# A change to a kernel

A Trainium2 kernel in Tile. Each change is traced through the code before it is run; then its result is given, and at the end why.

## The inputs

From the reference program:

~~~python
kernel_name = 'mk_adaln_ffn_d1_seqx_r2_eb3615'
_drawn_inputs = setup_inputs
def setup_inputs(seed: int=0):
    np.random.seed(seed)
    _w = jnp.asarray
    def _rec_inputs():
        import jax
        import jax.numpy as jnp
        _rk = jax.random.key(seed)
        x = -0.0003929 + 0.9999 * jax.random.normal(jax.random.fold_in(_rk, 1), (4, 1024, 512), jnp.float32)
        _lenS = 1024 - jax.random.randint(jax.random.fold_in(_rk, 7), (4,), 0, max(1, 1024 // 4) + 1, jnp.int32)
        _lenS2 = 1024 - jax.random.randint(jax.random.fold_in(_rk, 8), (4,), 0, max(1, 1024 // 4) + 1, jnp.int32)
        itok_B_0_63 = jax.random.randint(jax.random.fold_in(_rk, 11), (4,), 0, 64, jnp.int32)
        return (x, itok_B_0_63)
    x, itok_B_0_63 = _rec_inputs()
    def _L0_cond_setup():
        import jax, jax.numpy as jnp
        import numpy as np
        NUM_CATEGORIES = 64
        INPUT_DIM = 512
        HIDDEN_DIM = 512
        B = 128
        S = 64
        key = jax.random.key(seed)
        kx, kc, kw = jax.random.split(key, 3)
        x = jax.random.normal(kx, (B, S, INPUT_DIM), dtype=jnp.float32)
        cat_ids = jax.random.randint(kc, (B,), 0, NUM_CATEGORIES, dtype=jnp.int32)
        W = 0.02 * jax.random.normal(kw, (NUM_CATEGORIES, INPUT_DIM, HIDDEN_DIM), dtype=jnp.float32)
        b = jnp.zeros((NUM_CATEGORIES, HIDDEN_DIM), dtype=jnp.float32)
        return {'x': x, 'cat_ids': cat_ids, 'W': W, 'b': b}
    _L0_cond_all = _L0_cond_setup()
    _L0_cond_in = {k: v for k, v in _L0_cond_all.items() if k in ('W', 'b')}
    del _L0_cond_all
    def _L0_ffn_setup():
        import math
        import jax, jax.numpy as jnp
        import numpy as np
        B, S, D, F, E = (8, 1024, 512, 2048, 8)
        CAPACITY_FACTOR = 1.0
        key = jax.random.key(seed)
        k1, k2, k3, k4 = jax.random.split(key, 4)
        x = jax.random.normal(k1, (B, S, D), dtype=jnp.float32)
        Wr = jax.random.normal(k2, (D, E), dtype=jnp.float32) * (1.0 / math.sqrt(D))
        W1 = jax.random.normal(k3, (E, D, F), dtype=jnp.float32) * (1.0 / math.sqrt(D))
        W2 = jax.random.normal(k4, (E, F, D), dtype=jnp.float32) * (1.0 / math.sqrt(F))
        return {'x': x, 'Wr': Wr, 'W1': W1, 'W2': W2}
    _L0_ffn_all = _L0_ffn_setup()
    _L0_ffn_in = {k: v for k, v in _L0_ffn_all.items() if k in ('Wr', 'W1', 'W2')}
    del _L0_ffn_all
    return {'x': x, 'itok_B_0_63': itok_B_0_63, 'L0_cond_W': _L0_cond_in['W'], 'L0_cond_b': _L0_cond_in['b'], 'L0_ffn_Wr': _L0_ffn_in['Wr'], 'L0_ffn_W1': _L0_ffn_in['W1'], 'L0_ffn_W2': _L0_ffn_in['W2']}
def setup_inputs(seed=0):
    import zlib
    import numpy as np
    out = dict(_drawn_inputs(seed))
    spreads = {'L0_cond_b': (0.0, 0.1)}
    factors = {}
    for name, (base, spread) in spreads.items():
        noise = np.random.default_rng([zlib.crc32(name.encode()), seed]).standard_normal(out[name].shape)
        drawn = base * np.exp(spread * noise) if base else spread * noise
        out[name] = jnp.asarray(drawn.astype(out[name].dtype))
    for name, factor in factors.items():
        out[name] = (out[name] * factor).astype(out[name].dtype)
    return out
~~~

## The kernel

This version passes the check below.

~~~python
from contextlib import ExitStack
import concourse.bass as bass
import concourse.tile as tile
from concourse import mybir
from concourse.masks import make_identity, make_upper_triangular
from concourse._compat import with_exitstack
F32 = mybir.dt.float32
I32 = mybir.dt.int32
AF = mybir.ActivationFunctionType
ALU = mybir.AluOpType
AX = mybir.AxisListType
PSUM = bass.MemoryType.PSUM
DRAM = bass.MemoryType.DRAM
P = 128
FAR = 8192.0
@with_exitstack
def kernel_body(
    ctx: ExitStack,
    tc: tile.TileContext,
    x: bass.AP,
    cat: bass.AP,
    cond_w: bass.AP,
    cond_b: bass.AP,
    wr: bass.AP,
    w1: bass.AP,
    w2: bass.AP,
    out: bass.AP,
):
    nc = tc.nc
    B, S, D = x.shape
    NCAT = cond_w.shape[0]
    E, _, F = w1.shape
    T = B * S
    CAP = -(-T // E)
    KC = D // P
    NT = T // P
    GT = S // P
    XT = 4
    CT = XT * P
    HT = CT // 2
    SC = CAP // P
    HK = KC // 2
    HC = SC // 2
    HD = D // 2
    HB = 2
    NG = F // (2 * HB * P)
    W1G = 3
    NS = E * SC
    Q = 32
    ROW = 2
    xf = x.rearrange("b s d -> (b s) d")
    of = out.rearrange("b s d -> (b s) d")
    const = ctx.enter_context(tc.tile_pool(name="const", bufs=1))
    dram = ctx.enter_context(tc.tile_pool(name="dram", bufs=1, space=DRAM))
    w1p = ctx.enter_context(tc.tile_pool(name="w1p", bufs=W1G))
    xg = ctx.enter_context(tc.tile_pool(name="xg", bufs=SC))
    def keep_warm(pool, n):
        ps = pool.tile([P, D], F32, tag="t", name="ps_idle")
        for _ in range(n):
            nc.tensor.matmul(ps, lhsT=idle[:, 0:P], rhs=idle, start=True, stop=True)
    latest = [None]
    def behind(f, *at):
        with tc.issue_after(latest[0].ins):
            f(*at)
    def unordered(group, ins):
        tc.declare_no_dep(ins.ins, group=group, reason="distinct rows")
        tc.add_to_no_dep_group(group, ins.ins)
    cat_sb = const.tile([1, B], I32, name="cat_sb")
    nc.sync.dma_start(out=cat_sb, in_=cat.unsqueeze(0))
    ident = const.tile([P, P], F32, name="ident")
    make_identity(nc, ident)
    idle = const.tile([P, D], F32, name="idle")
    nc.vector.memset(idle, 0.0)
    wr_sb = const.tile([P, KC, Q], F32, name="wr_sb")
    nc.vector.memset(wr_sb, 0.0)
    nc.scalar.dma_start(
        out=wr_sb[:, :, 0:E], in_=wr.rearrange("(kc p) e -> p kc e", p=P)
    )
    zeros = const.tile([P, T * ROW // P], F32, name="zeros")
    nc.vector.memset(zeros, 0.0)
    slots = dram.tile([T, ROW], F32, name="slots")
    nc.scalar.dma_start(out=slots.rearrange("(p s) r -> p (s r)", p=P), in_=zeros)
    before = const.tile([P, P], F32, name="before")
    make_upper_triangular(nc, before, diag=False)
    ones = const.tile([P, P], F32, name="ones")
    nc.gpsimd.memset(ones, 1.0)
    def counted(name, shape, pattern, base=0, per_partition=0):
        whole = const.tile(shape, I32, name=f"{name}_i")
        nc.gpsimd.iota(whole, pattern=pattern, base=base, channel_multiplier=per_partition)
        real = const.tile(shape, F32, name=name)
        nc.vector.tensor_copy(real, whole)
        return real
    near = counted("near", [P, NT], [[P, NT]], base=-int(FAR), per_partition=1)
    first = counted("first", [P, E], [[-1, E]], base=E)
    carry = const.tile([P, E], F32, name="carry")
    nc.vector.memset(carry, 0.0)
    wrc = [const.tile([P, KC, Q], F32, name=f"wrc_{b}") for b in range(B)]
    for t in wrc:
        nc.vector.memset(t, 0.0)
    xc_dram = dram.tile([T, D], F32, name="xc_dram")
    table = const.tile([P, E, SC, ROW], F32, name="table")
    src_row = const.tile([P, NS], I32, name="src_row")
    dst_row = const.tile([P, NS], I32, name="dst_row")
    BANK = {1: "x", 2: "z", 3: "y", 4: "x", 5: "y", 6: "x", 7: "x"}
    OPENS = (1, 2, 5)
    LAST = {"x": 4, "y": 3, "z": 2}
    banks = {}
    def bank(pool, key, k, shape, name, bufs):
        tag = BANK[k]
        if k in OPENS:
            at = "_".join(str(n) for n in key)
            banks[key, tag] = pool.tile(shape, F32, tag=tag, bufs=bufs, name=f"{name}{tag}_{at}")
        return banks[key, tag]
    def sums(eng, a11, a12, a21, a22, s1, s2, s4):
        eng.tensor_tensor(s1, a21, a22, ALU.add)
        eng.tensor_tensor(a21, a11, a21, ALU.subtract)
        eng.tensor_tensor(s2, s1, a11, ALU.subtract)
        eng.tensor_tensor(s4, a12, s2, ALU.subtract)
    def differences(eng, b11, b12, b21, b22, t1, t2, t4):
        eng.tensor_tensor(t1, b12, b11, ALU.subtract)
        eng.tensor_tensor(b12, b22, b12, ALU.subtract)
        eng.tensor_tensor(t2, b22, t1, ALU.subtract)
        eng.tensor_tensor(t4, b21, t2, ALU.subtract)
    w1s, w2s = {}, {}
    def load_w1(e, g):
        t = w1p.tile([P, 7, HK, HB * P], F32, tag="w1", name=f"w1_{e}_{g}")
        for half in range(2):
            f = half * F // 2 + g * HB * P
            nc.sync.dma_start(
                out=t[:, 2 * half : 2 * half + 2, :, :].rearrange("p a k f -> p (a k) f"),
                in_=w1[e, :, f : f + HB * P].rearrange("(k p) f -> p k f", p=P),
            )
        w1s[e, g] = t
    def sum_w1(e, g):
        sums(nc.vector, *(w1s[e, g][:, k, :, :] for k in range(7)))
    with (
        tc.tile_pool(name="xin", bufs=3) as xin,
        tc.tile_pool(name="cw", bufs=2) as cwp,
        tc.tile_pool(name="wt", bufs=1) as wtp,
        tc.tile_pool(name="xt", bufs=4) as xtp,
        tc.tile_pool(name="xs", bufs=2) as xsp,
        tc.tile_pool(name="rt", bufs=2) as rt,
        tc.tile_pool(name="parts", bufs=1) as parts,
        tc.tile_pool(name="xco", bufs=1) as xco,
        tc.tile_pool(name="ps_l", bufs=1, space=PSUM) as ps_l,
        tc.tile_pool(name="ps_t", bufs=2, space=PSUM) as ps_t,
        tc.tile_pool(name="ps_x", bufs=1, space=PSUM) as ps_x,
    ):
        cond, xrows, xT, xS, wT, logits, routed = {}, {}, {}, {}, {}, {}, {}
        def load_batch(b):
            n = nc.sync.value_load(cat_sb[0:1, b : b + 1], min_val=0, max_val=NCAT - 1)
            w = cwp.tile([P, KC, D], F32, tag="cw", bufs=3, name=f"cw_{b}")
            nc.sync.dma_start(
                out=w,
                in_=cond_w[bass.ds(n, 1), :, :].rearrange("o (kc p) h -> p (o kc) h", p=P),
            )
            bias = cwp.tile([P, D], F32, tag="cb", bufs=3, name=f"cb_{b}")
            nc.sync.dma_start(
                out=bias, in_=cond_b[bass.ds(n, 1), :].to_broadcast([P, D])
            )
            bias_t = cwp.tile([P, KC], F32, tag="cbt", bufs=3, name=f"cbt_{b}")
            nc.sync.dma_start(
                out=bias_t, in_=cond_b[bass.ds(n, 1), :].rearrange("o (kc p) -> p (o kc)", p=P)
            )
            b11, b12, b21, b22 = (
                w[:, i * HK : (i + 1) * HK, j * HD : (j + 1) * HD]
                for i in range(2)
                for j in range(2)
            )
            wd = cwp.tile([P, 4, HK, HD], F32, tag="wd", name=f"wd_{b}")
            t1, t2, t3, t4 = (wd[:, k, :, :] for k in range(4))
            later_sums[b] = (b11, b12, b21, b22, t1, t2, t3, t4)
            cond[b] = (w, bias, bias_t, {1: b11, 2: b21, 3: b22, 4: t4, 5: t1, 6: t2, 7: t3})
        later_sums = {}
        def sum_w(b):
            b11, b12, b21, b22, t1, t2, t3, t4 = later_sums.pop(b)
            nc.vector.tensor_tensor(t1, b12, b11, ALU.subtract)
            nc.vector.tensor_tensor(t2, b22, t1, ALU.subtract)
            nc.vector.tensor_tensor(t3, b22, b12, ALU.subtract)
            nc.vector.tensor_tensor(t4, b21, t2, ALU.subtract)
        def load_x(c):
            t = xin.tile([P, XT, D], F32, tag="x", name=f"x_{c}")
            nc.sync.dma_start(
                out=t,
                in_=xf[c * CT : (c + 1) * CT, :].rearrange("(j p) d -> p j d", p=P),
            )
            xrows[c] = t
        def transpose_x(b, i):
            c, j = b * 2 + i // XT, i % XT
            if j == 0:
                xT[c] = xtp.tile([P, KC, CT], F32, tag="xT", name=f"xT_{c}")
            ps = ps_t.tile([P, KC, P], F32, tag="t", name=f"ps_xT_{c}_{j}")
            for kc in range(KC):
                nc.tensor.transpose(ps[:, kc, :], xrows[c][:, j, kc * P : (kc + 1) * P], ident)
            nc.scalar.copy(xT[c][:, :, j * P : (j + 1) * P], ps)
            if j == XT - 1:
                a11, a12, a21, a22 = (
                    xT[c][:, k * HK : (k + 1) * HK, half * HT : (half + 1) * HT]
                    for half in range(2)
                    for k in range(2)
                )
                t = xsp.tile([P, 4, HK, HT], F32, tag="xs", name=f"xs_{c}")
                s1, s2, s3, s4 = (t[:, k, :, :] for k in range(4))
                nc.vector.tensor_tensor(s1, a21, a22, ALU.add)
                nc.vector.tensor_tensor(s2, s1, a11, ALU.subtract)
                nc.vector.tensor_tensor(s3, a11, a21, ALU.subtract)
                nc.vector.tensor_tensor(s4, a12, s2, ALU.subtract)
                xS[c] = {1: a11, 2: a12, 3: s4, 4: a22, 5: s1, 6: s2, 7: s3}
        def transpose_w(b, hc):
            if hc == 0:
                wT[b] = wtp.tile([P, KC, D], F32, tag="wT", name=f"wT_{b}")
            ps = ps_t.tile([P, KC, P], F32, tag="t", name=f"ps_wT_{b}_{hc}")
            for kc in range(KC):
                nc.tensor.transpose(
                    ps[:, kc, :], cond[b][0][:, kc, hc * P : (hc + 1) * P], ident
                )
            nc.scalar.copy(wT[b][:, hc, :].rearrange("p (k n) -> p k n", n=P), ps)
        sums_of = {}
        def through(b):
            ps = ps_l.tile([P, D], F32, tag="m", name=f"ps_wr_{b}")
            for hc in range(KC):
                nc.tensor.matmul(
                    ps[hc * Q : (hc + 1) * Q, :],
                    lhsT=wr_sb[:, hc, :],
                    rhs=wT[b][:, hc, :],
                    start=True,
                    stop=True,
                )
            part = parts.tile([P, D], F32, tag="part", bufs=2, name=f"part_w_{b}")
            nc.scalar.copy(part, ps)
            ps = ps_l.tile([P, 1], F32, tag="n", name=f"ps_off_{b}")
            for hc in range(KC):
                nc.tensor.matmul(
                    ps[hc * Q : (hc + 1) * Q, :],
                    lhsT=wr_sb[:, hc, :],
                    rhs=cond[b][2][:, hc : hc + 1],
                    start=True,
                    stop=True,
                )
            off = rt.tile([P, 1], F32, tag="off", name=f"off_{b}")
            nc.vector.tensor_copy(off, ps)
            sums_of[b] = (part, off)
        def summed(into, part, name):
            n = D // P
            ps = ps_l.tile([P, n, P], F32, tag="n", name=name)
            for j in range(n):
                nc.tensor.transpose(ps[:, j, :], part[:, j * P : (j + 1) * P], ident)
            nc.vector.tensor_reduce(
                into, ps.rearrange("p j (g q) -> p j q g", q=Q)[:, :, 0:E, :], AX.X, ALU.add
            )
        def through_summed(b):
            summed(wrc[b][:, :, 0:E], sums_of[b][0], f"ps_wrT_{b}")
        def router(b, half):
            c = b * 2 + half
            ps = ps_l.tile([P, CT], F32, tag="m", name=f"ps_lT_{c}")
            for kc in range(KC):
                nc.tensor.matmul(
                    ps[kc * Q : (kc + 1) * Q, :],
                    lhsT=wrc[b][:, kc, :],
                    rhs=xT[c][:, kc, :],
                    start=True,
                    stop=True,
                )
            part = parts.tile([P, CT], F32, tag="part", bufs=2, name=f"part_{c}")
            nc.scalar.activation(part, ps, AF.Identity, bias=sums_of[b][1])
            logits[c] = part
        def router_summed(b, half):
            if half == 0:
                logits[b, "all"] = rt.tile([P, GT, E], F32, tag="lg", name=f"lg_{b}")
            lg = logits[b, "all"]
            c = b * 2 + half
            summed(lg[:, half * XT : (half + 1) * XT, :], logits.pop(c), f"ps_l_{c}")
        def over_experts(ap):
            return ap.unsqueeze(2).to_broadcast([P, GT, E])
        def choose(b):
            lg = logits.pop((b, "all"))
            top = rt.tile([P, GT], F32, tag="top", name=f"top_{b}")
            nc.vector.tensor_reduce(top, lg, AX.X, ALU.max)
            won = rt.tile([P, GT, E], F32, tag="won", name=f"won_{b}")
            nc.vector.tensor_tensor(won, lg, over_experts(top), ALU.is_equal)
            nc.vector.tensor_tensor(
                won, won, first.unsqueeze(1).to_broadcast([P, GT, E]), ALU.mult
            )
            best = rt.tile([P, GT], F32, tag="best", name=f"best_{b}")
            nc.vector.tensor_reduce(best, won, AX.X, ALU.max)
            hot = rt.tile([P, GT, E], F32, tag="hot", name=f"hot_{b}")
            nc.vector.tensor_tensor(hot, won, over_experts(best), ALU.is_equal)
            past = rt.tile([P, GT, E], F32, tag="past", name=f"past_{b}")
            nc.vector.tensor_copy(past[:, 0, :], carry)
            for j in range(1, GT):
                nc.vector.tensor_tensor(
                    past[:, j, :], past[:, j - 1, :], hot[:, j - 1, :], ALU.add
                )
            nc.vector.tensor_tensor(carry, past[:, GT - 1, :], hot[:, GT - 1, :], ALU.add)
            ex = rt.tile([P, GT, E], F32, tag="ex", name=f"ex_{b}")
            nc.vector.tensor_tensor(ex, lg, over_experts(top), ALU.subtract)
            nc.scalar.activation(ex, ex, AF.Exp)
            total = rt.tile([P, GT], F32, tag="total", name=f"total_{b}")
            nc.vector.tensor_reduce(total, ex, AX.X, ALU.add)
            row = rt.tile([P, GT, ROW], F32, tag="row", bufs=B, name=f"row_{b}")
            nc.vector.reciprocal(row[:, :, 0], total)
            nc.vector.tensor_copy(row[:, :, 1], near[:, b * GT : (b + 1) * GT])
            routed[b] = (hot, past, best, row)
        def rank(b):
            hot, past, best, row = routed.pop(b)
            rk = ps_l.tile([P, GT, E], F32, tag="n", name=f"rk_{b}")
            nc.tensor.matmul(rk, lhsT=before, rhs=hot, start=True, stop=False)
            nc.tensor.matmul(rk, lhsT=ones, rhs=past, start=False, stop=True)
            own = rt.tile([P, GT, E], F32, tag="own", name=f"own_{b}")
            nc.vector.tensor_tensor(own, rk, hot, ALU.mult)
            r = rt.tile([P, GT], F32, tag="r", name=f"r_{b}")
            nc.vector.tensor_reduce(r, own, AX.X, ALU.add)
            over = rt.tile([P, GT], F32, tag="over", name=f"over_{b}")
            nc.vector.tensor_scalar(over, r, float(CAP), FAR, ALU.is_ge, ALU.mult)
            at = rt.tile([P, GT], F32, tag="at", name=f"at_{b}")
            nc.vector.scalar_tensor_tensor(at, best, -float(CAP), r, ALU.mult, ALU.add)
            dest = rt.tile([P, GT], I32, tag="dest", bufs=B, name=f"dest_{b}")
            nc.vector.scalar_tensor_tensor(dest, at, float(E * CAP), over, ALU.add, ALU.add)
            for j in range(GT):
                unordered(
                    "slots",
                    nc.gpsimd.indirect_dma_start(
                        out=slots,
                        out_offset=bass.IndirectOffsetOnAxis(ap=dest[:, j : j + 1], axis=0),
                        in_=row[:, j, :],
                        in_offset=None,
                        bounds_check=T - 1,
                        oob_is_err=False,
                    ),
                )
        def linear(b, g, k):
            key = ("lin", b, g)
            c = b * 2 + g
            ps = bank(ps_x, key, k, [P, 2, HD], "xc", bufs=2 if BANK[k] == "x" else 1)
            _, bias, _, right = cond[b]
            for j in range(2):
                for kc in range(HK):
                    nc.tensor.matmul(
                        ps[:, j, :],
                        lhsT=xS[c][k][:, kc, j * P : (j + 1) * P],
                        rhs=right[k][:, kc, :],
                        start=(k in OPENS and j == 0 and kc == 0),
                        stop=(k == LAST[BANK[k]] and j == 1 and kc == HK - 1),
                        skip_group_check=True,
                    )
            def plus_bias(into, half):
                nc.vector.tensor_tensor(
                    into,
                    ps,
                    bias[:, half * HD : (half + 1) * HD].unsqueeze(1).to_broadcast([P, 2, HD]),
                    ALU.add,
                )
            def block(i, j):
                return xco.tile([P, 2, HD], F32, tag=f"c{i}{j}", name=f"xc{i}{j}_{c}")
            def done(t, i, j):
                at = c * CT + i * HT
                nc.sync.dma_start(
                    out=xc_dram[at : at + HT, j * HD : (j + 1) * HD].rearrange(
                        "(j p) d -> p j d", p=P
                    ),
                    in_=t,
                )
            if k in (1, 6, 7):
                banks[key, k] = parts.tile([P, 2, HD], F32, tag=f"s{k}", name=f"s{k}_{b}_{g}")
                plus_bias(banks[key, k], 0 if k == 1 else 1)
            if k in (2, 3):
                t = block(0, int(k == 3))
                latest[0] = nc.vector.tensor_tensor(
                    t, ps, banks.pop((key, 1 if k == 2 else 6)), ALU.add
                )
                done(t, 0, int(k == 3))
            if k == 7:
                t = block(1, 1)
                nc.vector.tensor_tensor(t, banks[key, "y"], banks.pop((key, 7)), ALU.add)
                done(t, 1, 1)
            if k == 4:
                t = block(1, 0)
                plus_bias(t, 0)
                done(t, 1, 0)
        ORDER = (
            [(0, k) for k in (1, 2, 6, 5, 7)]
            + [(1, 1), (0, 4), (0, 3)]
            + [(1, k) for k in (6, 5, 7, 2, 4, 3)]
        )
        X, WT, WM, WS = transpose_x, transpose_w, through, through_summed
        R, RS = router, router_summed
        beside = {
            (0, 0): [(sum_w, 0), (WM, 0)],
            (0, 1): [(X, 0, 4), (X, 0, 5), (WS, 0)],
            (0, 2): [(X, 0, 6), (X, 0, 7), (R, 0, 0)],
            (0, 3): [(WT, 1, 0)],
            (0, 4): [(WT, 1, 1), (RS, 0, 0)],
            (0, 5): [(WT, 1, 2), (R, 0, 1)],
            (0, 6): [(WT, 1, 3)],
            (0, 7): [(X, 1, 0), (WM, 1), (RS, 0, 1), (choose, 0)],
            (0, 8): [(X, 1, 1), (behind, sum_w, 1)],
            (0, 9): [(X, 1, 2), (WS, 1)],
            (0, 10): [(X, 1, 3)],
            (0, 11): [(X, 1, 4), (R, 1, 0)],
            (0, 12): [(X, 1, 5), (rank, 0)],
            (0, 13): [(X, 1, 6), (X, 1, 7), (RS, 1, 0)],
            (1, 0): [(R, 1, 1), (WT, 2, 0)],
            (1, 1): [(WT, 2, 1)],
            (1, 2): [(RS, 1, 1), (choose, 1), (WT, 2, 2)],
            (1, 3): [(WT, 2, 3)],
            (1, 4): [(X, 2, 0), (WM, 2)],
            (1, 5): [(X, 2, 1), (rank, 1)],
            (1, 6): [(X, 2, 2), (WS, 2)],
            (1, 7): [(X, 2, 3)],
            (1, 8): [(X, 2, 4), (R, 2, 0)],
            (1, 9): [(X, 2, 5), (behind, sum_w, 2)],
            (1, 10): [(X, 2, 6), (RS, 2, 0)],
            (1, 11): [(X, 2, 7)],
            (1, 12): [(R, 2, 1), (WT, 3, 0)],
            (1, 13): [(WT, 3, 1)],
            (2, 0): [(WT, 3, 2), (RS, 2, 1), (choose, 2)],
            (2, 1): [(X, 3, 0), (WT, 3, 3)],
            (2, 2): [(X, 3, 1), (WM, 3)],
            (2, 3): [(X, 3, 2), (rank, 2)],
            (2, 4): [(X, 3, 3), (WS, 3)],
            (2, 5): [(X, 3, 4)],
            (2, 6): [(X, 3, 5), (R, 3, 0)],
            (2, 7): [(X, 3, 6)],
            (2, 8): [(X, 3, 7), (RS, 3, 0)],
            (2, 9): [(behind, sum_w, 3)],
            (2, 10): [(R, 3, 1)],
            (2, 12): [(RS, 3, 1), (choose, 3)],
            (2, 11): [(behind, sum_w1, 0, 0)],
            (3, 2): [(rank, 3)],
            (3, 4): [(behind, sum_w1, 0, 1)],
            (3, 7): [(behind, sum_w1, 0, 2)],
        }
        loads = {
            (0, 0): [(load_x, 3)],
            (0, 2): [(load_x, 4)],
            (0, 11): [(load_x, 5)],
            (1, 0): [(load_batch, 3), (load_x, 6)],
            (1, 5): [(load_w1, 0, 0)],
            (1, 8): [(load_x, 7)],
            (1, 12): [(load_w1, 0, 1)],
            (2, 3): [(load_w1, 0, 2)],
        }
        with tc.manual_schedule(engines={mybir.EngineType.PE, mybir.EngineType.SP}):
            load_x(0)
            load_batch(0)
            load_x(1)
            load_batch(1)
            load_x(2)
            load_batch(2)
            keep_warm(ps_t, 6)
            for i in range(XT):
                transpose_x(0, i)
            for hc in range(KC):
                transpose_w(0, hc)
            for b in range(B):
                for i, (g, k) in enumerate(ORDER):
                    linear(b, g, k)
                    for f, *at in loads.get((b, i), []) + beside.get((b, i), []):
                        f(*at)
            keep_warm(ps_t, 7)
        nc.scalar.dma_start(
            out=table.rearrange("p e c r -> p e (c r)"),
            in_=slots.rearrange("(e p c) r -> p e (c r)", e=E, c=SC),
        )
        token = table.rearrange("p e c r -> p (e c) r")[:, :, 1]
        nc.gpsimd.tensor_scalar(src_row, token, FAR, float(T - 1), ALU.add, ALU.min)
        nc.gpsimd.tensor_scalar(dst_row, token, FAR, None, ALU.add)
    xep = ctx.enter_context(tc.tile_pool(name="xep", bufs=1, reuse_waits="tile"))
    snap = ctx.enter_context(tc.tile_pool(name="snap", bufs=1, reuse_waits="tile"))
    xr = ctx.enter_context(tc.tile_pool(name="xr", bufs=SC, reuse_waits="tile"))
    rowp = ctx.enter_context(tc.tile_pool(name="rowp", bufs=2, reuse_waits="tile"))
    hp = ctx.enter_context(tc.tile_pool(name="hp", bufs=NG, reuse_waits="tile"))
    w2p = ctx.enter_context(tc.tile_pool(name="w2p", bufs=1, reuse_waits="tile"))
    ps_e = ctx.enter_context(tc.tile_pool(name="ps_e", bufs=2, space=PSUM, reuse_waits="tile"))
    ps_p = ctx.enter_context(tc.tile_pool(name="ps_p", bufs=2, space=PSUM, reuse_waits="tile"))
    rows, residual, xes, hs = {}, {}, {}, {}
    def load_w2(e):
        names = ("b11", "b12", "b21", "b22", "t1", "t2", "t4")
        t = {k: w2p.tile([P, NG * HB, D // 2], F32, tag=k, name=f"w2_{k}_{e}") for k in names}
        for k in ("b11", "b21", "b12", "b22"):
            i, j = int(k[1]) - 1, int(k[2]) - 1
            nc.sync.dma_start(
                out=t[k],
                in_=w2[
                    e, i * F // 2 : (i + 1) * F // 2, j * D // 2 : (j + 1) * D // 2
                ].rearrange("(m p) d -> p m d", p=P),
            )
        w2s[e] = t
    def sum_w2(e, part):
        m = slice(part * NG * HB // 2, (part + 1) * NG * HB // 2)
        names = ("b11", "b12", "b21", "b22", "t1", "t2", "t4")
        differences(nc.vector, *(w2s[e][k][:, m, :] for k in names))
    def gather(e, pool, source, into, at):
        for c in range(SC):
            n = e * SC + c
            into[n] = pool.tile([P, D], F32, tag="rows", name=f"rows_{n}")
            nc.gpsimd.indirect_dma_start(
                out=into[n],
                out_offset=None,
                in_=source,
                in_offset=bass.IndirectOffsetOnAxis(ap=at[:, c : c + 1], axis=0),
            )
    def fetch(e):
        at = rowp.tile([P, 2 * SC], I32, tag="at", name=f"at_{e}")
        n = min(2 * SC, NS - e * SC)
        nc.vector.tensor_copy(at[:, 0:n], src_row[:, e * SC : e * SC + n])
        gather(e, xr, xf, residual, at[:, 0:SC])
        if e + 1 < E:
            gather(e + 1, xg, xc_dram, rows, at[:, SC : 2 * SC])
    def transpose_rows(e, c):
        if c == 0:
            xes[e] = xep.tile([P, 7, HK, HC * P], F32, tag="xe", name=f"xe_{e}")
        t = xes[e]
        r = rows.pop(e * SC + c)
        ps = ps_e.tile([P, KC, P], F32, tag="t", name=f"ps_e_{e}_{c}")
        for kc in range(KC):
            nc.tensor.transpose(ps[:, kc, :], r[:, kc * P : (kc + 1) * P], ident)
        half, at = divmod(c, HC)
        nc.vector.tensor_copy(
            t[:, 2 * half : 2 * half + 2, :, at * P : (at + 1) * P].rearrange(
                "p b k n -> p (b k) n"
            ),
            ps,
        )
        if c == SC - 1:
            differences(nc.vector, *(t[:, k, :, :] for k in (0, 2, 1, 3, 4, 5, 6)))
    LEFT = {1: 0, 2: 1, 3: 6, 4: 3, 5: 4, 6: 5, 7: 2}
    RIGHT1 = {1: 0, 2: 1, 3: 3, 4: 6, 5: 4, 6: 5, 7: 2}
    RIGHT2 = {1: "b11", 2: "b21", 3: "b22", 4: "t4", 5: "t1", 6: "t2", 7: "b12"}
    def first_layer(e, g, k):
        key = (1, e, g)
        ps = bank(ps_p, key, k, [P, HB, HC * P], "h", bufs=2)
        for j in range(HB):
            for kc in range(HK):
                nc.tensor.matmul(
                    ps[:, j, :],
                    lhsT=w1s[e, g][:, LEFT[k], kc, j * P : (j + 1) * P],
                    rhs=xes[e][:, RIGHT1[k], kc, :],
                    start=(k in OPENS and j == 0 and kc == 0),
                    stop=(k == LAST[BANK[k]] and j == HB - 1 and kc == HK - 1),
                    skip_group_check=True,
                )
        if k == 1:
            hs[e, g] = hp.tile([P, 7, HB, HC * P], F32, tag="h", name=f"h_{e}_{g}")
        h = hs[e, g]
        if k in (1, 6, 7):
            banks[key, k] = snap.tile([P, HB, HC * P], F32, tag=f"s{k}", name=f"s{k}_{e}_{g}")
            nc.scalar.copy(banks[key, k], ps)
        def total(into, ps, part):
            latest[0] = nc.vector.tensor_tensor(into, ps, part, ALU.add)
            nc.scalar.activation(into, into, AF.Relu)
        if k == 2:
            total(h[:, 0, :, :], ps, banks.pop((key, 1)))
        if k == 7:
            total(h[:, 3, :, :], banks[key, "y"], banks.pop((key, 7)))
        if k == 4:
            nc.scalar.activation(h[:, 1, :, :], ps, AF.Relu)
        if k == 3:
            total(h[:, 2, :, :], ps, banks.pop((key, 6)))
            sums(nc.vector, *(h[:, i, :, :] for i in range(7)))
    def second_layer(e, k):
        key = (2, e)
        ps = bank(ps_p, key, k, [P, HC, HD], "y", bufs=2)
        def add(ps, half, at, part):
            n = e * SC + half * HC + at
            row = residual[n][:, part * HD : (part + 1) * HD]
            nc.vector.scalar_tensor_tensor(
                row, ps[:, at, :], table[:, e, half * HC + at, 0:1], row, ALU.mult, ALU.add
            )
        for at in range(HC):
            for m in range(NG * HB):
                nc.tensor.matmul(
                    ps[:, at, :],
                    lhsT=hs[e, m // HB][:, LEFT[k], m % HB, at * P : (at + 1) * P],
                    rhs=w2s[e][RIGHT2[k]][:, m, :],
                    start=(k in OPENS and at == 0 and m == 0),
                    stop=(k == LAST[BANK[k]] and at == HC - 1 and m == NG * HB - 1),
                    skip_group_check=True,
                )
            if k in (1, 2):
                add(ps, 0, at, 0)
            if k in (6, 3):
                add(ps, 0, at, 1)
            if k == 7:
                add(ps, 1, at, 1)
                add(banks[key, "y"], 1, at, 1)
            if k == 4:
                add(ps, 1, at, 0)
            if k in (3, 4):
                n = e * SC + (k == 4) * HC + at
                unordered(
                    "out",
                    nc.gpsimd.indirect_dma_start(
                        out=of,
                        out_offset=bass.IndirectOffsetOnAxis(ap=dst_row[:, n : n + 1], axis=0),
                        in_=residual.pop(n),
                        in_offset=None,
                        bounds_check=T - 1,
                        oob_is_err=False,
                    )
                )
    with tc.manual_schedule(engines={mybir.EngineType.SP}):
        gather(0, xg, xc_dram, rows, src_row)
        for c in range(SC):
            transpose_rows(0, c)
        for e in range(E):
            for g in range(NG):
                first_layer(e, g, 1)
                first_layer(e, g, 2)
                if g > 0:
                    first_layer(e, g - 1, 4)
                    first_layer(e, g - 1, 3)
                    ahead = e * NG + g - 1 + W1G
                    if ahead < E * NG:
                        load_w1(*divmod(ahead, NG))
                    if ahead > W1G and ahead <= E * NG:
                        behind(sum_w1, *divmod(ahead - 1, NG))
                if g >= 2:
                    behind(sum_w2, e, g - 2)
                if g == 1:
                    behind(fetch, e)
                if e == 0 and g > 0:
                    if g == 1:
                        load_w2(0)
                    q = slice((g - 1) * T // (NG - 1) // P * P, g * T // (NG - 1) // P * P)
                    nc.sync.dma_start(out=of[q, :], in_=xf[q, :])
                first_layer(e, g, 6)
                first_layer(e, g, 5)
                first_layer(e, g, 7)
            second_layer(e, 1)
            first_layer(e, NG - 1, 4)
            first_layer(e, NG - 1, 3)
            if (e + 1) * NG - 1 + W1G < E * NG:
                load_w1(e + 1, W1G - 1)
            if e + 1 < E:
                behind(sum_w1, e + 1, W1G - 2)
            for c, k in enumerate((2, 6, 5, 7)):
                second_layer(e, k)
                if e + 1 < E:
                    transpose_rows(e + 1, c)
            second_layer(e, 3)
            second_layer(e, 4)
            if e + 1 < E:
                load_w2(e + 1)
_INS = ["x", "itok_B_0_63", "L0_cond_W", "L0_cond_b", "L0_ffn_Wr", "L0_ffn_W1", "L0_ffn_W2"]
_OUTS = [((4, 1024, 512), "float32")]
def kernel(**inputs):
    import numpy as _np
    import concourse.bacc as _bacc
    import concourse.tile as _tile
    from concourse import mybir as _mybir
    from concourse.bass_utils import run_bass_kernel_spmd as _run
    nc = _bacc.Bacc("TRN2", target_bir_lowering=False, num_devices=1)
    arrays, args = {}, []
    for name in _INS:
        a = _np.ascontiguousarray(inputs[name])
        arrays[f"in_{name}_dram"] = a
        args.append(
            nc.dram_tensor(
                f"in_{name}_dram", a.shape, _mybir.dt.from_np(a.dtype), kind="ExternalInput"
            ).ap()
        )
    for i, (shape, dtype) in enumerate(_OUTS):
        dt = _mybir.dt.from_np(_np.dtype(dtype))
        args.append(nc.dram_tensor(f"out_{i}_dram", shape, dt, kind="ExternalOutput").ap())
    with _tile.TileContext(nc) as tc:
        kernel_body(tc, *args)
    r = _run(nc, [arrays], core_ids=[0])
    return r.results[0]["out_0_dram"]
~~~

## The check

Each version is built for the chip and then run in the instruction-level simulator with its race detector on. The run must end, and the outputs must be finite and agree with the reference within bounds. A version can fail by a data race, a semaphore race, a deadlock, NaN or inf, wrong values, a read of memory that it has not written, or a refusal by the build. The simulator fills memory that was never written with NaN and refuses most reads of bytes that still belong to an earlier tile. Tile gives a tile its slot at its first write; tiles of one tag take their slots in the order in which the code first writes them, while other ready work may be reordered; a deadlock over slots is found when the kernel is built.

## Change 1, to the kernel above

~~~diff
--- before.py
+++ after.py
@@ -97,8 +97,8 @@
     wrc = [const.tile([P, KC, Q], F32, name=f"wrc_{b}") for b in range(B)]
     for t in wrc:
         nc.vector.memset(t, 0.0)
-    xc_dram = dram.tile([T, D], F32, name="xc_dram")
-    table = const.tile([P, E, SC, ROW], F32, name="table")
+    xc_dram = [dram.tile([T, HD], F32, name=f"xc{j}_dram") for j in range(2)]
+    table = const.tile([P, SC, E, ROW], F32, name="table")
     src_row = const.tile([P, NS], I32, name="src_row")
     dst_row = const.tile([P, NS], I32, name="dst_row")
     BANK = {1: "x", 2: "z", 3: "y", 4: "x", 5: "y", 6: "x", 7: "x"}
@@ -141,7 +141,6 @@
         tc.tile_pool(name="xs", bufs=2) as xsp,
         tc.tile_pool(name="rt", bufs=2) as rt,
         tc.tile_pool(name="parts", bufs=1) as parts,
-        tc.tile_pool(name="xco", bufs=1) as xco,
         tc.tile_pool(name="ps_l", bufs=1, space=PSUM) as ps_l,
         tc.tile_pool(name="ps_t", bufs=2, space=PSUM) as ps_t,
         tc.tile_pool(name="ps_x", bufs=1, space=PSUM) as ps_x,
@@ -313,9 +312,9 @@
             over = rt.tile([P, GT], F32, tag="over", name=f"over_{b}")
             nc.vector.tensor_scalar(over, r, float(CAP), FAR, ALU.is_ge, ALU.mult)
             at = rt.tile([P, GT], F32, tag="at", name=f"at_{b}")
-            nc.vector.scalar_tensor_tensor(at, best, -float(CAP), r, ALU.mult, ALU.add)
+            nc.vector.scalar_tensor_tensor(at, r, float(E), best, ALU.mult, ALU.subtract)
             dest = rt.tile([P, GT], I32, tag="dest", bufs=B, name=f"dest_{b}")
-            nc.vector.scalar_tensor_tensor(dest, at, float(E * CAP), over, ALU.add, ALU.add)
+            nc.vector.scalar_tensor_tensor(dest, at, float(E), over, ALU.add, ALU.add)
             for j in range(GT):
                 unordered(
                     "slots",
@@ -331,7 +330,11 @@
         def linear(b, g, k):
             key = ("lin", b, g)
             c = b * 2 + g
-            ps = bank(ps_x, key, k, [P, 2, HD], "xc", bufs=2 if BANK[k] == "x" else 1)
+            if (b, g, k) == (B - 1, 1, 5):
+                banks[key, "y"] = ps_l.tile([P, 2, HD], F32, tag="m", name="xcy_last")
+                ps = banks[key, "y"]
+            else:
+                ps = bank(ps_x, key, k, [P, 2, HD], "xc", bufs=2 if BANK[k] == "x" else 1)
             _, bias, _, right = cond[b]
             for j in range(2):
                 for kc in range(HK):
@@ -350,31 +353,27 @@
                     bias[:, half * HD : (half + 1) * HD].unsqueeze(1).to_broadcast([P, 2, HD]),
                     ALU.add,
                 )
-            def block(i, j):
-                return xco.tile([P, 2, HD], F32, tag=f"c{i}{j}", name=f"xc{i}{j}_{c}")
             def done(t, i, j):
                 at = c * CT + i * HT
                 nc.sync.dma_start(
-                    out=xc_dram[at : at + HT, j * HD : (j + 1) * HD].rearrange(
-                        "(j p) d -> p j d", p=P
-                    ),
+                    out=xc_dram[j][at : at + HT, :].rearrange("(j p) d -> p j d", p=P),
                     in_=t,
                 )
             if k in (1, 6, 7):
-                banks[key, k] = parts.tile([P, 2, HD], F32, tag=f"s{k}", name=f"s{k}_{b}_{g}")
+                banks[key, k] = parts.tile(
+                    [P, 2, HD], F32, tag=f"s{k}", bufs=2, name=f"s{k}_{b}_{g}"
+                )
                 plus_bias(banks[key, k], 0 if k == 1 else 1)
             if k in (2, 3):
-                t = block(0, int(k == 3))
-                latest[0] = nc.vector.tensor_tensor(
-                    t, ps, banks.pop((key, 1 if k == 2 else 6)), ALU.add
-                )
+                t = banks.pop((key, 1 if k == 2 else 6))
+                latest[0] = nc.vector.tensor_tensor(t, ps, t, ALU.add)
                 done(t, 0, int(k == 3))
-            if k == 7:
-                t = block(1, 1)
-                nc.vector.tensor_tensor(t, banks[key, "y"], banks.pop((key, 7)), ALU.add)
+            if k == (7 if b < B - 1 else 5):
+                t = banks.pop((key, 7))
+                nc.vector.tensor_tensor(t, banks[key, "y"], t, ALU.add)
                 done(t, 1, 1)
             if k == 4:
-                t = block(1, 0)
+                t = parts.tile([P, 2, HD], F32, tag="c", bufs=2, name=f"xc10_{c}")
                 plus_bias(t, 0)
                 done(t, 1, 0)
         ORDER = (
@@ -382,6 +381,10 @@
             + [(1, 1), (0, 4), (0, 3)]
             + [(1, k) for k in (6, 5, 7, 2, 4, 3)]
         )
+        ORDERS = [ORDER] * (B - 1) + [
+            [(g, k) for g in range(2) for k in (1, 2, 6, 7, 4)]
+            + [(g, k) for k in (5, 3) for g in range(2)]
+        ]
         X, WT, WM, WS = transpose_x, transpose_w, through, through_summed
         R, RS = router, router_summed
         beside = {
@@ -420,15 +423,14 @@
             (2, 4): [(X, 3, 3), (WS, 3)],
             (2, 5): [(X, 3, 4)],
             (2, 6): [(X, 3, 5), (R, 3, 0)],
-            (2, 7): [(X, 3, 6)],
-            (2, 8): [(X, 3, 7), (RS, 3, 0)],
+            (2, 7): [(X, 3, 6), (X, 3, 7)],
+            (2, 8): [(R, 3, 1), (RS, 3, 0)],
             (2, 9): [(behind, sum_w, 3)],
-            (2, 10): [(R, 3, 1)],
-            (2, 12): [(RS, 3, 1), (choose, 3)],
+            (2, 10): [(RS, 3, 1), (choose, 3)],
             (2, 11): [(behind, sum_w1, 0, 0)],
-            (3, 2): [(rank, 3)],
-            (3, 4): [(behind, sum_w1, 0, 1)],
-            (3, 7): [(behind, sum_w1, 0, 2)],
+            (3, 0): [(rank, 3)],
+            (3, 5): [(behind, sum_w1, 0, 1)],
+            (3, 9): [(behind, sum_w1, 0, 2)],
         }
         loads = {
             (0, 0): [(load_x, 3)],
@@ -453,18 +455,20 @@
             for hc in range(KC):
                 transpose_w(0, hc)
             for b in range(B):
-                for i, (g, k) in enumerate(ORDER):
+                for i, (g, k) in enumerate(ORDERS[b]):
                     linear(b, g, k)
                     for f, *at in loads.get((b, i), []) + beside.get((b, i), []):
                         f(*at)
-            keep_warm(ps_t, 7)
+            keep_warm(ps_t, 2)
         nc.scalar.dma_start(
-            out=table.rearrange("p e c r -> p e (c r)"),
-            in_=slots.rearrange("(e p c) r -> p e (c r)", e=E, c=SC),
+            out=table.rearrange("p c e r -> p (c e r)"),
+            in_=slots.rearrange("(p s) r -> p (s r)", p=P),
         )
-        token = table.rearrange("p e c r -> p (e c) r")[:, :, 1]
-        nc.gpsimd.tensor_scalar(src_row, token, FAR, float(T - 1), ALU.add, ALU.min)
-        nc.gpsimd.tensor_scalar(dst_row, token, FAR, None, ALU.add)
+        token = table[:, :, :, 1].rearrange("p c e -> p e c")
+        for row, *ops in ((src_row, float(T - 1), ALU.add, ALU.min), (dst_row, None, ALU.add)):
+            nc.gpsimd.tensor_scalar(
+                row.rearrange("p (e c) -> p e c", c=SC), token, FAR, *ops
+            )
     xep = ctx.enter_context(tc.tile_pool(name="xep", bufs=1, reuse_waits="tile"))
     snap = ctx.enter_context(tc.tile_pool(name="snap", bufs=1, reuse_waits="tile"))
     xr = ctx.enter_context(tc.tile_pool(name="xr", bufs=SC, reuse_waits="tile"))
@@ -490,40 +494,52 @@
         m = slice(part * NG * HB // 2, (part + 1) * NG * HB // 2)
         names = ("b11", "b12", "b21", "b22", "t1", "t2", "t4")
         differences(nc.vector, *(w2s[e][k][:, m, :] for k in names))
-    def gather(e, pool, source, into, at):
-        for c in range(SC):
-            n = e * SC + c
-            into[n] = pool.tile([P, D], F32, tag="rows", name=f"rows_{n}")
-            nc.gpsimd.indirect_dma_start(
-                out=into[n],
-                out_offset=None,
-                in_=source,
-                in_offset=bass.IndirectOffsetOnAxis(ap=at[:, c : c + 1], axis=0),
-            )
+    def gather(e, pool, sources, into, at):
+        n = D // len(sources)
+        for j, source in enumerate(sources):
+            for c in range(SC):
+                if j == 0:
+                    into[e * SC + c] = pool.tile(
+                        [P, D], F32, tag="rows", name=f"rows_{e * SC + c}"
+                    )
+                nc.gpsimd.indirect_dma_start(
+                    out=into[e * SC + c][:, j * n : (j + 1) * n],
+                    out_offset=None,
+                    in_=source,
+                    in_offset=bass.IndirectOffsetOnAxis(ap=at[:, c : c + 1], axis=0),
+                )
     def fetch(e):
         at = rowp.tile([P, 2 * SC], I32, tag="at", name=f"at_{e}")
         n = min(2 * SC, NS - e * SC)
         nc.vector.tensor_copy(at[:, 0:n], src_row[:, e * SC : e * SC + n])
-        gather(e, xr, xf, residual, at[:, 0:SC])
+        gather(e, xr, [xf], residual, at[:, 0:SC])
         if e + 1 < E:
             gather(e + 1, xg, xc_dram, rows, at[:, SC : 2 * SC])
-    def transpose_rows(e, c):
-        if c == 0:
+    def transpose_rows(e, c, parts=range(2)):
+        if e not in xes:
             xes[e] = xep.tile([P, 7, HK, HC * P], F32, tag="xe", name=f"xe_{e}")
         t = xes[e]
-        r = rows.pop(e * SC + c)
-        ps = ps_e.tile([P, KC, P], F32, tag="t", name=f"ps_e_{e}_{c}")
-        for kc in range(KC):
-            nc.tensor.transpose(ps[:, kc, :], r[:, kc * P : (kc + 1) * P], ident)
+        r = rows[e * SC + c]
         half, at = divmod(c, HC)
+        n = len(parts)
+        lo = parts[0] * HK
+        ps = ps_e.tile([P, KC, P], F32, tag="t", name=f"ps_e_{e}_{c}_{lo}")
+        for kc in range(n * HK):
+            nc.tensor.transpose(ps[:, kc, :], r[:, (lo + kc) * P : (lo + kc + 1) * P], ident)
         nc.vector.tensor_copy(
-            t[:, 2 * half : 2 * half + 2, :, at * P : (at + 1) * P].rearrange(
-                "p b k n -> p (b k) n"
-            ),
-            ps,
+            t[
+                :, 2 * half + parts[0] : 2 * half + parts[0] + n, :, at * P : (at + 1) * P
+            ].rearrange("p b k n -> p (b k) n"),
+            ps[:, 0 : n * HK, :],
         )
         if c == SC - 1:
-            differences(nc.vector, *(t[:, k, :, :] for k in (0, 2, 1, 3, 4, 5, 6)))
+            b11, b21, b12, b22, t1, t2, t4 = (t[:, k, :, :] for k in range(7))
+            if 0 in parts:
+                nc.vector.tensor_tensor(t1, b12, b11, ALU.subtract)
+            if 1 in parts:
+                nc.vector.tensor_tensor(t2, b22, t1, ALU.subtract)
+                nc.vector.tensor_tensor(b12, b22, b12, ALU.subtract)
+                nc.vector.tensor_tensor(t4, b21, t2, ALU.subtract)
     LEFT = {1: 0, 2: 1, 3: 6, 4: 3, 5: 4, 6: 5, 7: 2}
     RIGHT1 = {1: 0, 2: 1, 3: 3, 4: 6, 5: 4, 6: 5, 7: 2}
     RIGHT2 = {1: "b11", 2: "b21", 3: "b22", 4: "t4", 5: "t1", 6: "t2", 7: "b12"}
@@ -565,7 +581,7 @@
             n = e * SC + half * HC + at
             row = residual[n][:, part * HD : (part + 1) * HD]
             nc.vector.scalar_tensor_tensor(
-                row, ps[:, at, :], table[:, e, half * HC + at, 0:1], row, ALU.mult, ALU.add
+                row, ps[:, at, :], table[:, half * HC + at, e, 0:1], row, ALU.mult, ALU.add
             )
         for at in range(HC):
             for m in range(NG * HB):
@@ -599,31 +615,42 @@
                         oob_is_err=False,
                     )
                 )
-    with tc.manual_schedule(engines={mybir.EngineType.SP}):
+    def between(e, g):
+        if g > 0:
+            first_layer(e, g - 1, 4)
+            first_layer(e, g - 1, 3)
+            ahead = e * NG + g - 1 + W1G
+            if ahead < E * NG:
+                load_w1(*divmod(ahead, NG))
+            if ahead > W1G and ahead <= E * NG:
+                behind(sum_w1, *divmod(ahead - 1, NG))
+        if g >= 2:
+            behind(sum_w2, e, g - 2)
+        if g == 1:
+            behind(fetch, e)
+        if e == 0 and g > 0:
+            if g == 1:
+                load_w2(0)
+            q = slice((g - 1) * T // (NG - 1) // P * P, g * T // (NG - 1) // P * P)
+            nc.sync.dma_start(out=of[q, :], in_=xf[q, :])
+    with tc.manual_schedule(engines={mybir.EngineType.PE, mybir.EngineType.SP}):
         gather(0, xg, xc_dram, rows, src_row)
-        for c in range(SC):
-            transpose_rows(0, c)
+        for k, part in ((1, [0]), (5, [0]), (2, [1])):
+            for c in range(SC):
+                transpose_rows(0, c, part)
+                if (k, c) in ((1, HC - 1), (5, SC - 1), (2, HC - 1)):
+                    for g in range(2):
+                        first_layer(0, g, k)
         for e in range(E):
             for g in range(NG):
+                if e == 0 and g < 2:
+                    first_layer(e, g, 6)
+                    first_layer(e, g, 7)
+                    between(e, g)
+                    continue
                 first_layer(e, g, 1)
                 first_layer(e, g, 2)
-                if g > 0:
-                    first_layer(e, g - 1, 4)
-                    first_layer(e, g - 1, 3)
-                    ahead = e * NG + g - 1 + W1G
-                    if ahead < E * NG:
-                        load_w1(*divmod(ahead, NG))
-                    if ahead > W1G and ahead <= E * NG:
-                        behind(sum_w1, *divmod(ahead - 1, NG))
-                if g >= 2:
-                    behind(sum_w2, e, g - 2)
-                if g == 1:
-                    behind(fetch, e)
-                if e == 0 and g > 0:
-                    if g == 1:
-                        load_w2(0)
-                    q = slice((g - 1) * T // (NG - 1) // P * P, g * T // (NG - 1) // P * P)
-                    nc.sync.dma_start(out=of[q, :], in_=xf[q, :])
+                between(e, g)
                 first_layer(e, g, 6)
                 first_layer(e, g, 5)
                 first_layer(e, g, 7)
~~~

### Trace

1. The hunks in order.
 - `xc_dram` becomes two DRAM tiles [4096, 256]; `table` becomes [P, SC, E, ROW].
 - Pool `xco` goes.
 - `dest` is recomputed.
 - `linear`: the last y bank comes from `ps_l` tag `m`; tags s1, s6, s7 get two slots; a new tag `c` has two; sums go in place.
 - `ORDERS` gives batch 3 its own order; `beside` moves.
 - The `table` load and the two row computations are reshaped.
 - `gather` takes a list of sources; `transpose_rows` takes `parts`.
 - `second_layer` reindexes `table`.
 - The expert phase has a new opening for e=0, `between`, and PE joins SP in `manual_schedule`.

2. Sizes: D=512, KC=4, HK=2, HD=256, E=8, CAP=512, SC=4, HC=2, NG=2048/512=4, T=4096. `HD` is bound before `xc_dram` uses it.

3. Is the new slot number consistent? `best` is E−e, so `at` = 8r−8+e and `dest` = 8r+e (+8192 when r ≥ 512). The largest kept value is 8·511+7 = 4095, and dropped ones exceed `bounds_check=T - 1`. The load gives partition p rows 32p to 32p+31, and 32p+8c+e is r=4p+c, expert e. That is `table[p, c, e]`, and the old "(e p c)" layout also had r=4p+c. `token` viewed as p e c matches `src_row` as p (e c), and the unpacked `*ops` restore the old arguments. `table[:, half * HC + at, e, 0:1]` agrees. Closed.

4. Does SBUF still fit in the first phase? Bytes per partition:
 - const 7296, w1p 43008, xg 8192, xin 24576;
 - cw 24576+6144+96+16384 = 47200, wt 8192, xt 32768, xs 16384;
 - rt about 3904;
 - parts 4096 + 3·2·2048 + 2·2048 = 20480.

 The total is 212000. The Trainium skill's SBUF page leaves 224−16, about 208 KiB. It fits by about 800 bytes. PSUM: ps_l 2, ps_t 2, ps_x 2+1+1, eight banks.

5. Does batch 3's order hold up? It is (0: 1,2,6,7,4), (1: 1,2,6,7,4), then 5 for both, then 3 for both. s6 and s7 of both groups are alive together, and `bufs=2` covers that. y of g=0 lives in ps_x's only y slot until (0,3); y of g=1 takes tag `m`, whose last user, `R 3,1`, ran at (2,8). `k == (7 if b < B - 1 else 5)` reads y only after product 5 and pops s7 stored at 7. C22 is M5 plus the snapshot, as before. The in-place adds overwrite a snapshot that nobody else reads. `rank 3` at (3,0) follows `choose 3` at (2,10), which follows `RS 3,1`. Closed.

6. `gather(0, xg, xc_dram, ...)`: with two sources n=256, and each half of a row is fetched from its own tensor; with `[xf]` n=512. `at` is a 1-column slice each time. All four rows get both halves before the transposes of part 1. Closed.

7. `transpose_rows(0, c, part)`. The loop `for k, part in ((1, [0]), (5, [0]), (2, [1]))` runs c=0..3 for each entry, so part 0 is transposed twice. Does the repeat spoil anything? The second pass rewrites b11, b12 and t1 with equal values, before `b12` is turned into b22−b12 in pass 2. Product 1 reads index 0 after c=1; product 5 reads t1 (index 4) after c=3; product 2 reads index 1 after c=1 of part 1. t2, the new b12 and t4 follow at c=3 of that pass. Wasteful, but right in value.

8. PSUM in the expert phase: x, y, z have two slots each, and g=0, 1 take both of each. Product 7 reads `banks[key, "y"]` opened by 5. x_0 and y_0 close at `first_layer(0, 0, 4)` and `(0, 0, 3)`, before g=2 opens x. No bank is short.

9. Now the snapshots: `snap = ctx.enter_context(tc.tile_pool(name="snap", bufs=1, reuse_waits="tile"))` is unchanged, with tags s1, s6, s7 of one slot each. For s1: product 1 of g=0 and g=1 run before product 2. The copy into s1_0_1 needs s1_0_0 freed by `total(h[:, 0, :, :], ps, banks.pop((key, 1)))` of g=0. That needs only product 2 of g=0. On PE, the matmuls after product 1 of g=1 are transposes, 5, 5, 2; none touches x_0_1. So 2 of g=0 runs, s1 is freed, and s1_0_1 is copied before product 6 of g=1 wants the bank. This one resolves.

10. Does s6 resolve the same way? s6_g is written at product 6 and last read at product 3, `total(h[:, 2, :, :], ps, banks.pop((key, 6)))`. The old order put 4 and 3 of g−1 before 6 of g, so one slot was enough. The new lines are:
 `first_layer(e, g, 6)`, `first_layer(e, g, 7)`, `between(e, g)`.
 For g=0, `between` does nothing, since `if g > 0` fails. The PE order is therefore 6(g0), 7(g0), 6(g1), 7(g1), 4(g0), 3(g0).

11. Following it by hand: 6(g0) fills x_0_0 and ACT copies it to s6_0_0, taking the only s6 slot. 7(g0) runs; s7_0_0 is copied and freed by its total. 6(g1) runs into x_0_1. The ACT copy into s6_0_1 then wants the s6 slot, still held by s6_0_0 until the total of 3(g0). 7(g1) accumulates into the same x_0_1 bank that the s6_0_1 copy must read first, so it waits for that copy. 3(g0) is behind 7(g1) on PE.

12. Can anything break the ring? Reordering PE could, by pulling 4(g0) and 3(g0) ahead. But the block is now `tc.manual_schedule(engines={mybir.EngineType.PE, mybir.EngineType.SP})`, so PE keeps the written order. The Trainium skill's TensorE page also has matmuls in program order on the chip, only weight loads being pulled ahead. No other reader frees s6_0_0, and `bufs` for it is not overridden in `snap.tile(...)`. The cycle is: copy s6_0_1 → release of s6_0_0 → matmul 3(g0) → matmul 7(g1) → copy s6_0_1.

13. Later groups use the old relative order: for g=2, `between(0, 2)` issues 4 and 3 of g=1 before 6(g2). Only the e=0, g=1 trip is affected, but it always occurs.

14. Weighing: addresses, space, values and first-phase slots close. The s6 cycle is certain on every schedule that keeps the PE order, and it concerns slots, so the build should meet it before any simulation. The forecast is a deadlock over tag s6, found when the kernel is built.

Verdict before the run: it deadlocks (chance of passing: 4 in 100).

### Result

The version deadlocked.

~~~text
DeadlockException: Deadlock detected!
Tile w1_0_3_1628 (needed by I-1629, InstDMACopy from kernel.py::129) is waiting for a slot of tag 'w1' of pool 'w1p' (bufs=3); all of that tag's slots are held by w1_0_0_770, w1_0_1_935, w1_0_2_1061.
Tile s6_0_1_1603 (needed by I-1604, InstTensorCopy from kernel.py::564) is waiting for a slot of tag 's6' of pool 'snap' (bufs=1); all of that tag's slots are held by s6_0_0_1589.
If the tiles on a line above must be live at the same time, raise bufs= for their tag or give some of them another tag.
  line 693, in kernel: with _tile.TileContext(nc) as tc:
~~~

## Trying a fix

Steps 10 to 12 found this ring: the message's s6_0_1_1603 waits on s6_0_0_1589 in pool snap, bufs=1. The w1_0_3_1628 line follows from it, since w1_0_0_770 stays held until product 3 of g=0. Products 4 and 3 of g=0 must precede product 6 of g=1.

~~~diff
--- before.py
+++ after.py
@@ -645,7 +645,7 @@
             for g in range(NG):
                 if e == 0 and g < 2:
+                    between(e, g)
                     first_layer(e, g, 6)
                     first_layer(e, g, 7)
-                    between(e, g)
                     continue
                 first_layer(e, g, 1)
~~~

The PE order becomes 6, 7, 4, 3 of g=0, then 6, 7 of g=1, so s6_0_0 is read before s6_0_1 needs its slot, and w1_0_0 is released for w1_0_3. No byte or bank is added: x, y and z keep two slots each, and g=0 closes its x and y before g=2 opens new ones. The remaining risk is a hidden fault in the split gathers, the repeated part-0 transposes or the PE order of later experts; recounting found none. Chance of passing: 87 in 100.

The patched version passed the check.

The patched version passed, so the ring is gone and the check found no second fault behind it; it was not run on a chip. The patch cures the fault and gives up only the place of products 6 and 7 of g=1 ahead of 4 and 3 of g=0. "Products 4 and 3 of g=0 must precede product 6 of g=1" is too strong: by the code, 3(g0) ahead of 7(g1) breaks the ring, as would a second `s6` slot of 2048 bytes.

## Why change 1 failed

The rule is in the code: pool `snap` gives each snapshot tag one slot, and a PE under `manual_schedule` keeps the written order, so a snapshot's last read may not stand behind work that waits for the next snapshot of that tag. Before the change, 4 and 3 of g-1 stood ahead of 6 of g in every group, and `manual_schedule` did not list PE.

On a chip. The build stops while the instructions are being ordered, so no program exists and nothing reaches a chip.

The trace in hindsight. The forecast was right, and steps 10 to 12 decided it. The trace did not foresee the `w1` line, which adds no second cause. Recounted, the 212000 bytes of step 4 leave about 800 under about 212,800, and the first phase uses 2+2+4 PSUM banks.

The failing build listed no `s1` tile as waiting, in line with step 9. It left the values, addresses and races of steps 3 and 5 to 7 unsettled, since no simulation took place. The patched version keeps those lines and passed in the simulator with its race detector on, which supports these steps.

To carry over. When a change reorders matmul products on an engine with a fixed order, list for each one-slot snapshot tag its first write and last read, and check that the last read for one group does not stand behind work that waits for the next group's copy.
